# A change to a kernel

A Trainium2 kernel in Tile for eight cores. Each change is traced through the code before it is run; then its result is given, and at the end why.

## The reference

~~~python
import numpy as np
import jax
import jax.numpy as jnp
def _softmax(x, axis=-1):
    return jax.nn.softmax(x, axis=axis)
def _gelu(x):
    return jax.nn.gelu(x, approximate=True)
def _silu(x):
    return jax.nn.silu(x)
def _sigmoid(x):
    return jax.nn.sigmoid(x)
def _layernorm(x, axis=-1, eps=1e-05):
    m = jnp.mean(x, axis=axis, keepdims=True)
    v = jnp.var(x, axis=axis, keepdims=True)
    return (x - m) / jnp.sqrt(v + eps)
def _scatter_add(tgt, idx, src, axis=0):
    return tgt.at[idx].add(src)
def _segment_sum(src, seg, n):
    return jax.ops.segment_sum(src, seg, n)
kernel_name = 'mk_macaron_d1_jaxref_r8_bac1ad'
def setup_float32(seed: int=0):
    np.random.seed(seed)
    _w = jnp.asarray
    def _L0_attn_setup():
        import jax, jax.numpy as jnp
        import numpy as np
        N_HEADS = 16
        EPS = 1e-06
        key = jax.random.key(0)
        ks = jax.random.split(key, 10)
        B, T, D = (2, 256, 128)
        x = jax.random.normal(ks[0], (B, T, D), dtype=jnp.float32)
        norm_w = jnp.ones((D,), dtype=jnp.float32)
        bound = float(np.sqrt(6.0 / (D + D)))
        def lin(k):
            return jax.random.uniform(k, (D, D), dtype=jnp.float32, minval=-bound, maxval=bound)
        Wq, Wk, Wv, Wo = (lin(ks[1]), lin(ks[2]), lin(ks[3]), lin(ks[4]))
        bq = jnp.zeros((D,), dtype=jnp.float32)
        bk = jnp.zeros((D,), dtype=jnp.float32)
        bv = jnp.zeros((D,), dtype=jnp.float32)
        bo = jnp.zeros((D,), dtype=jnp.float32)
        return {'x': x, 'norm_w': norm_w, 'Wq': Wq, 'bq': bq, 'Wk': Wk, 'bk': bk, 'Wv': Wv, 'bv': bv, 'Wo': Wo, 'bo': bo}
    _L0_attn_in = _L0_attn_setup()
    def _L0_ffn_setup():
        import jax, jax.numpy as jnp
        import numpy as np
        D_MODEL = 128
        MLP_DIM = 512
        N_EXPERTS = 8
        B, T = (4, 128)
        key = jax.random.key(0)
        ks = jax.random.split(key, 7)
        scale_in = (1.0 / D_MODEL) ** 0.5
        scale_out = (1.0 / MLP_DIM) ** 0.5
        bound_g = (1.0 / D_MODEL) ** 0.5
        w_gate = jax.random.uniform(ks[0], (D_MODEL, N_EXPERTS), minval=-bound_g, maxval=bound_g, dtype=jnp.float32)
        b_gate = jax.random.uniform(ks[1], (N_EXPERTS,), minval=-bound_g, maxval=bound_g, dtype=jnp.float32)
        W1 = jax.random.uniform(ks[2], (N_EXPERTS, D_MODEL, MLP_DIM), minval=-scale_in, maxval=scale_in, dtype=jnp.float32)
        b1 = jnp.zeros((N_EXPERTS, MLP_DIM), dtype=jnp.float32)
        W2 = jax.random.uniform(ks[3], (N_EXPERTS, MLP_DIM, D_MODEL), minval=-scale_out, maxval=scale_out, dtype=jnp.float32)
        b2 = jnp.zeros((N_EXPERTS, D_MODEL), dtype=jnp.float32)
        x = jax.random.normal(ks[4], (B, T, D_MODEL), dtype=jnp.float32)
        return {'x': x, 'w_gate': w_gate, 'b_gate': b_gate, 'W1': W1, 'b1': b1, 'W2': W2, 'b2': b2}
    _L0_ffn_in = _L0_ffn_setup()
    _d = {'L0_attn_x': _L0_attn_in['x'], 'L0_attn_norm_w': _L0_attn_in['norm_w'], 'L0_attn_Wq': _L0_attn_in['Wq'], 'L0_attn_bq': _L0_attn_in['bq'], 'L0_attn_Wk': _L0_attn_in['Wk'], 'L0_attn_bk': _L0_attn_in['bk'], 'L0_attn_Wv': _L0_attn_in['Wv'], 'L0_attn_bv': _L0_attn_in['bv'], 'L0_attn_Wo': _L0_attn_in['Wo'], 'L0_attn_bo': _L0_attn_in['bo'], 'L0_ffn_w_gate': _L0_ffn_in['w_gate'], 'L0_ffn_b_gate': _L0_ffn_in['b_gate'], 'L0_ffn_W1': _L0_ffn_in['W1'], 'L0_ffn_b1': _L0_ffn_in['b1'], 'L0_ffn_W2': _L0_ffn_in['W2'], 'L0_ffn_b2': _L0_ffn_in['b2']}
    _x0 = _d['L0_attn_x']
    _d['L0_attn_x'] = jax.random.normal(jax.random.fold_in(jax.random.key(0), 1), (8, 256, 128), dtype=_x0.dtype)
    del _x0
    return _d
def reference_float32(L0_attn_x, L0_attn_norm_w, L0_attn_Wq, L0_attn_bq, L0_attn_Wk, L0_attn_bk, L0_attn_Wv, L0_attn_bv, L0_attn_Wo, L0_attn_bo, L0_ffn_w_gate, L0_ffn_b_gate, L0_ffn_W1, L0_ffn_b1, L0_ffn_W2, L0_ffn_b2):
    def _L0_attn_ref(x, norm_w, Wq, bq, Wk, bk, Wv, bv, Wo, bo):
        import jax, jax.numpy as jnp
        import numpy as np
        N_HEADS = 16
        EPS = 1e-06
        B, T, D = x.shape
        H = N_HEADS
        hd = D // H
        xn = x * jax.lax.rsqrt(jnp.mean(x * x, axis=-1, keepdims=True) + EPS) * norm_w
        q = (xn @ Wq.T + bq).reshape(B, T, H, hd).transpose(0, 2, 1, 3)
        k = (xn @ Wk.T + bk).reshape(B, T, H, hd).transpose(0, 2, 1, 3)
        v = (xn @ Wv.T + bv).reshape(B, T, H, hd).transpose(0, 2, 1, 3)
        scale = 1.0 / jnp.sqrt(jnp.asarray(hd, dtype=x.dtype))
        scores = jnp.einsum('bhqd,bhkd->bhqk', q, k) * scale
        causal = jnp.triu(jnp.ones((T, T), dtype=bool), k=1)
        scores = jnp.where(causal, jnp.asarray(-jnp.inf, dtype=scores.dtype), scores)
        attn = jax.nn.softmax(scores, axis=-1)
        out = jnp.einsum('bhqk,bhkd->bhqd', attn, v)
        out = out.transpose(0, 2, 1, 3).reshape(B, T, D)
        out = out @ Wo.T + bo
        return xn + out
    def _L0_ffn_ref(x, w_gate, b_gate, W1, b1, W2, b2):
        import jax, jax.numpy as jnp
        import numpy as np
        D_MODEL = 128
        MLP_DIM = 512
        N_EXPERTS = 8
        B, T = (4, 128)
        b, t, d = x.shape
        x_flat = x.reshape(b * t, d)
        logits = x_flat @ w_gate + b_gate
        probs = jax.nn.softmax(logits, axis=-1)
        route_p = jnp.max(probs, axis=-1)
        route_idx = jnp.argmax(probs, axis=-1)
        h = jnp.einsum('nd,edm->enm', x_flat, W1) + b1[:, None, :]
        h = jax.nn.relu(h)
        y = jnp.einsum('enm,emd->end', h, W2) + b2[:, None, :]
        n = b * t
        out = y[route_idx, jnp.arange(n)] * route_p[:, None]
        return out.reshape(b, t, d)
    x = L0_attn_x
    x = x + 0.5 * _L0_ffn_ref(_layernorm(x, axis=-1), L0_ffn_w_gate, L0_ffn_b_gate, L0_ffn_W1, L0_ffn_b1, L0_ffn_W2, L0_ffn_b2)
    x = x + _L0_attn_ref(_layernorm(x, axis=-1), L0_attn_norm_w, L0_attn_Wq, L0_attn_bq, L0_attn_Wk, L0_attn_bk, L0_attn_Wv, L0_attn_bv, L0_attn_Wo, L0_attn_bo)
    x = x + 0.5 * _L0_ffn_ref(_layernorm(x, axis=-1), L0_ffn_w_gate, L0_ffn_b_gate, L0_ffn_W1, L0_ffn_b1, L0_ffn_W2, L0_ffn_b2)
    return x
_drawn_inputs = setup_float32
def setup_float32(seed=0):
    import zlib
    import numpy as np
    out = dict(_drawn_inputs(seed))
    spreads = {'L0_attn_norm_w': (1.0, 0.2),
     'L0_attn_bq': (0.0, 0.8),
     'L0_attn_bk': (0.0, 0.8),
     'L0_attn_bv': (0.0, 0.1),
     'L0_attn_bo': (0.0, 0.1),
     'L0_ffn_b1': (0.0, 0.8),
     'L0_ffn_b2': (0.0, 0.424)}
    factors = {'L0_ffn_b_gate': 6.653}
    for name, (base, spread) in spreads.items():
        noise = np.random.default_rng([zlib.crc32(name.encode()), seed]).standard_normal(out[name].shape)
        drawn = base * np.exp(spread * noise) if base else spread * noise
        out[name] = jnp.asarray(drawn.astype(out[name].dtype))
    for name, factor in factors.items():
        out[name] = (out[name] * factor).astype(out[name].dtype)
    return out
def setup_inputs():
    return {k: jnp.asarray(v).astype(jnp.bfloat16) for k, v in setup_float32(0).items()}
def reference(**inputs):
    out = reference_float32(**{k: v.astype(jnp.float32) for k, v in inputs.items()})
    return jax.tree.map(lambda v: v.astype(jnp.bfloat16), out)
~~~

## The kernel

This version passes the check below. Lines that stand in the diff are not repeated here, as marked.

~~~python
# ... lines 1 to 26 stand in the diff
            return psA.tile(list(shape), dt, name=name, tag="A")
# ... lines 28 to 280 stand in the diff
        ffn(x2, mine, "b")
        every = const.tile([128, 8, 256], BF16, name="every")
        with tc.collective(replica_groups=[list(range(8))], shared_outs=[every[:]], sems=1) as cc:
# ... lines 284 to 289 stand in the diff
~~~

## The check

Each version is built for the chip and then run in the instruction-level simulator with its race detector on. The run must end, and the outputs must be finite and agree with the reference within bounds. A version can fail by a data race, a semaphore race, a deadlock, NaN or inf, wrong values, a read of memory that it has not written, or a refusal by the build. The simulator fills memory that was never written with NaN and refuses most reads of bytes that still belong to an earlier tile. Tile gives a tile its slot at its first write; tiles of one tag take their slots in the order in which the code first writes them, while other ready work may be reordered; a deadlock over slots is found when the kernel is built.

## Change 1, to the kernel above

~~~diff
--- before.py
+++ after.py
@@ -1,26 +1,26 @@
+import math
+from contextlib import ExitStack
 from concourse import mybir, masks
-import concourse.bass as bass
 FP32 = mybir.dt.float32
 BF16 = mybir.dt.bfloat16
-U32 = mybir.dt.uint32
+I32 = mybir.dt.int32
 ALU = mybir.AluOpType
 ACT = mybir.ActivationFunctionType
 AX = mybir.AxisListType
 E = 8
 H = 16
-NEG = -1.0e30
-DVE_EXPERTS = (1, 3, 5, 7)
+DVE_MT = (2, 1, 2, 1, 2, 1, 2, 1)
 def input_shard_spec():
     return {"L0_attn_x": (("core_a", "core_b", "hbm"), None, None)}
 def kernel(tc, ins, outs):
     nc = tc.nc
     out = outs[0]
     x_in = ins["L0_attn_x"]
-    from contextlib import ExitStack
-    with ExitStack() as es:
+    es = ExitStack()
+    with es:
         const = es.enter_context(tc.sbuf_pool(name="const", bufs=1))
-        work = es.enter_context(tc.sbuf_pool(name="work", bufs=2))
-        hpool = es.enter_context(tc.sbuf_pool(name="hp", bufs=3))
+        work = es.enter_context(tc.sbuf_pool(name="work", bufs=1))
+        hpool = es.enter_context(tc.sbuf_pool(name="hp", bufs=4))
         psA = es.enter_context(tc.psum_pool(name="psA", bufs=3))
         psB = es.enter_context(tc.psum_pool(name="psB", bufs=2))
         def A(name, shape=(128, 1024), dt=FP32):
@@ -28,253 +28,244 @@
         def B(name, shape=(128, 512), dt=FP32):
             return psB.tile(list(shape), dt, name=name, tag="B")
         xbf = const.tile([128, 2, 128], BF16, name="xbf")
-        nc.sync.dma_start(out=xbf[:], in_=x_in[0].rearrange("(t p) d -> p t d", p=128))
+        nc.sync.dma_start(out=xbf[:], in_=x_in[0].rearrange("(p t) d -> p t d", t=2))
         wg = const.tile([128, E], BF16, name="wg")
-        nc.sync.dma_start(out=wg[:], in_=ins["L0_ffn_w_gate"][:, :])
+        nc.scalar.dma_start(out=wg[:], in_=ins["L0_ffn_w_gate"][:, :])
         bg = const.tile([1, E], BF16, name="bg")
-        nc.sync.dma_start(out=bg[:], in_=ins["L0_ffn_b_gate"][:].rearrange("(o e) -> o e", o=1))
+        nc.scalar.dma_start(out=bg[:], in_=ins["L0_ffn_b_gate"][:].rearrange("(o e) -> o e", o=1))
         b1r = const.tile([E, 512], BF16, name="b1r")
-        nc.sync.dma_start(out=b1r[:], in_=ins["L0_ffn_b1"][:, :])
+        nc.gpsimd.dma_start(out=b1r[:], in_=ins["L0_ffn_b1"][:, :])
         b2r = const.tile([E, 128], BF16, name="b2r")
-        nc.sync.dma_start(out=b2r[:], in_=ins["L0_ffn_b2"][:, :])
+        nc.gpsimd.dma_start(out=b2r[:], in_=ins["L0_ffn_b2"][:, :])
         W1 = const.tile([128, E, 512], BF16, name="W1")
         W2 = const.tile([128, E, 4, 128], BF16, name="W2")
+        wqkvo = const.tile([128, 4, 128], BF16, name="wqkvo")
+        brow = const.tile([4, 128], BF16, name="brow")
+        nw = const.tile([128, 128], BF16, name="nw")
         for e in range(0, E, 2):
             nc.sync.dma_start(out=W1[:, e:e + 2, :], in_=ins["L0_ffn_W1"][e:e + 2].rearrange("e d m -> d e m"))
-            nc.gpsimd.dma_start(out=W2[:, e:e + 2], in_=ins["L0_ffn_W2"][e:e + 2].rearrange("e (p t) d -> p e t d", t=4))
-        wqkvo = const.tile([128, 4, 128], BF16, name="wqkvo")
+            nc.sync.dma_start(out=W2[:, e:e + 2], in_=ins["L0_ffn_W2"][e:e + 2].rearrange("e (p t) d -> p e t d", t=4))
+        for j, nm in enumerate(("bq", "bk", "bv", "bo")):
+            nc.gpsimd.dma_start(out=brow[j:j + 1, :], in_=ins["L0_attn_" + nm][:].rearrange("(o e) -> o e", o=1))
         for j, nm in enumerate(("Wq", "Wk", "Wv", "Wo")):
-            nc.sync.dma_start(out=wqkvo[:, j, :], in_=ins["L0_attn_" + nm][:, :])
-        brow = const.tile([1, 4, 128], BF16, name="brow")
-        for j, nm in enumerate(("bq", "bk", "bv", "bo")):
-            nc.sync.dma_start(out=brow[:, j, :], in_=ins["L0_attn_" + nm][:].rearrange("(o e) -> o e", o=1))
-        nw = const.tile([128, 128], BF16, name="nw")
-        nc.sync.dma_start(out=nw[:], in_=ins["L0_attn_norm_w"][:].rearrange("(o e) -> o e", o=1).to_broadcast([128, 128]))
+            nc.gpsimd.dma_start(out=wqkvo[:, j, :], in_=ins["L0_attn_" + nm][:, :])
+        nc.gpsimd.dma_start(out=nw[:], in_=ins["L0_attn_norm_w"][:].rearrange("(o e) -> o e", o=1).to_broadcast([128, 128]))
+        mhalf = const.tile([128, 2], FP32, name="mhalf")
+        nc.vector.memset(mhalf[:], -0.5)
         ident = const.tile([128, 128], BF16, name="ident")
-        masks.make_identity(nc, ident[:])
+        nc.gpsimd.memset(ident[:], 0.0)
+        nc.gpsimd.affine_select(out=ident[:], in_=ident[:], compare_op=ALU.not_equal, fill=1.0, base=0,
+                                pattern=[[-1, 128]], channel_multiplier=1)
         identf = const.tile([128, 128], FP32, name="identf")
-        nc.vector.tensor_copy(identf[:], ident[:])
-        ones = const.tile([1, 256], BF16, name="ones")
+        ones = const.tile([1, 128], BF16, name="ones")
         nc.vector.memset(ones[:], 1.0)
+        keep = const.tile([128, 128], BF16, name="keep")
+        nc.gpsimd.memset(keep[:], 1.0)
+        nc.gpsimd.affine_select(out=keep[:], in_=keep[:], compare_op=ALU.is_ge, fill=0.0, base=0,
+                                pattern=[[1, 128]], channel_multiplier=-1)
+        va = const.tile([128, 2, H, 9], BF16, name="va")
+        nc.gpsimd.memset(va[:], 1.0)
+        def rsqrt(var, eps, nm):
+            v = work.tile([128, 2], FP32, name="v" + nm)
+            r = work.tile([128, 2], FP32, name="r" + nm)
+            nc.vector.tensor_scalar(v[:], var, eps[0], eps[1], ALU.mult, ALU.add)
+            nc.gpsimd.tensor_tensor(r[:], v[:], mhalf[:], ALU.pow)
+            return r
+        def layer_stats(x32, eps, nm):
+            st = work.tile([128, 2, 6], FP32, name="st" + nm)
+            mv = work.tile([128, 2, 2], FP32, name="mv" + nm)
+            for t in range(2):
+                nc.vector.bn_stats(out=st[:, t, :], in_=x32[:, t, :])
+            for t in range(2):
+                nc.vector.bn_aggr(out=mv[:, t, :], in_=st[:, t, :])
+            return mv, rsqrt(mv[:, :, 1], eps, nm)
+        def transposed(src, nm, natural=False):
+            pt = B("pt" + nm, (128, 2, 128), BF16)
+            for t in range(2):
+                nc.tensor.transpose(pt[:, t, :], src[:, t, :], ident[:])
+            if natural:
+                xT = work.tile([128, 256], BF16, name="xN" + nm)
+                nc.vector.tensor_copy(xT[:].rearrange("d (p t) -> d t p", t=2), pt[:])
+                return xT
+            xT = work.tile([128, 2, 128], BF16, name="xT" + nm)
+            nc.vector.tensor_copy(xT[:], pt[:])
+            return xT
+        def ffn(x32, dst, nm, setup=None):
+            mv, rs = layer_stats(x32, (1.0, 1e-5), nm)
+            xn32 = work.tile([128, 2, 128], FP32, name="xn32" + nm)
+            hi = work.tile([128, 2, 128], BF16, name="hi" + nm)
+            lo = work.tile([128, 2, 128], BF16, name="lo" + nm)
+            for t in range(2):
+                nc.vector.tensor_scalar(hi[:, t, :], x32[:, t, :], mv[:, t, 0:1], rs[:, t:t + 1], ALU.subtract, ALU.mult)
+            xT = transposed(hi, nm)
+            for t in range(2):
+                nc.vector.tensor_scalar(xn32[:, t, :], x32[:, t, :], mv[:, t, 0:1], rs[:, t:t + 1], ALU.subtract, ALU.mult)
+            nc.gpsimd.tensor_sub(lo[:], xn32[:], hi[:])
+            if setup is not None:
+                b1T, nb1T, corr = setup()
+                ffn.consts = (b1T, nb1T, corr)
+            b1T, nb1T, corr = ffn.consts
+            def routing():
+                lT = transposed(lo, "l" + nm)
+                pg = B("pg" + nm, (128, 2, E))
+                for t in range(2):
+                    nc.tensor.matmul(pg[:, t, :], ones[:], bg[:], start=True, stop=False)
+                    nc.tensor.matmul(pg[:, t, :], xT[:, t, :], wg[:], start=False, stop=False)
+                    nc.tensor.matmul(pg[:, t, :], lT[:, t, :], wg[:], start=False, stop=True)
+                lg = work.tile([128, 2, E], FP32, name="lg" + nm)
+                nc.vector.tensor_copy(lg[:], pg[:])
+                mx = work.tile([128, 2, 8], FP32, name="mx" + nm)
+                ix = work.tile([128, 2, 8], mybir.dt.uint32, name="ix" + nm)
+                for t in range(2):
+                    nc.vector.max(mx[:, t, :], lg[:, t, :])
+                for t in range(2):
+                    nc.vector.max_index(ix[:, t, :], mx[:, t, :], lg[:, t, :])
+                ixf = work.tile([128, 2], FP32, name="ixf" + nm)
+                nc.vector.tensor_copy(ixf[:], ix[:, :, 0])
+                nmx = work.tile([128, 2], FP32, name="nmx" + nm)
+                nc.vector.tensor_scalar(nmx[:], mx[:, :, 0], -1.0, math.log(2.0), ALU.mult, ALU.add)
+                se = work.tile([128, 2], FP32, name="se" + nm)
+                ex = work.tile([128, 2, E], FP32, name="ex" + nm)
+                for t in range(2):
+                    nc.scalar.activation(ex[:, t, :], lg[:, t, :], ACT.Exp, bias=nmx[:, t:t + 1], accum_out=se[:, t:t + 1])
+                hp = work.tile([128, 2], FP32, name="hp" + nm)
+                nc.vector.reciprocal(hp[:], se[:])
+                w = work.tile([128, 2, E], FP32, name="w" + nm)
+                for t in range(2):
+                    nc.vector.tensor_scalar(w[:, t, :], iota8[:], ixf[:, t:t + 1], hp[:, t:t + 1], ALU.is_equal, ALU.mult)
+                po = B("po" + nm, (E, 2, 128))
+                for t in range(2):
+                    nc.tensor.transpose(po[:, t, :], w[:, t, :], identf[:])
+                wT = work.tile([E, 2, 128], FP32, name="wT" + nm)
+                nc.scalar.copy(wT[:], po[:])
+                return w, wT
+            acc = work.tile([128, 2, 128], FP32, name="acc" + nm)
+            hs = [None] * E
+            w = wT = None
+            for s in range(E + 2):
+                if s < E:
+                    e = s
+                    ph = A("ph%d" % e + nm, (128, 4, 256))
+                    for mt in range(4):
+                        nc.tensor.matmul(ph[:, mt, :], W1[:, e, mt::4], xT[:].rearrange("p t c -> p (t c)"), start=True, stop=True)
+                    h = hpool.tile([128, 4, 256], BF16, name="h%d" % e + nm, tag="h")
+                    n = DVE_MT[e]
+                    for mt in range(n, 4):
+                        nc.scalar.activation(h[:, mt, :], ph[:, mt, :], ACT.Relu, bias=b1T[:, e, mt:mt + 1])
+                    nc.vector.tensor_tensor(h[:, 0:n, :], ph[:, 0:n, :], nb1T[:, e, 0:n].unsqueeze(2).to_broadcast([128, n, 256]), ALU.max)
+                    hs[e] = h
+                if s == 1:
+                    w, wT = routing()
+                    pc = B("pcr" + nm, (128, 2, 128))
+                    for t in range(2):
+                        nc.tensor.matmul(pc[:, t, :], wT[:, t, :], corr[:], start=True, stop=True)
+                    nc.vector.tensor_tensor(acc[:], pc[:], x32[:], ALU.add)
+                if s >= 2:
+                    e = s - 2
+                    py = B("py%d" % e + nm, (128, 2, 128))
+                    for t in range(2):
+                        for mt in range(4):
+                            nc.tensor.matmul(py[:, t, :], hs[e][:, mt, t * 128:t * 128 + 128], W2[:, e, mt, :], start=(mt == 0), stop=(mt == 3))
+                    for t in range(2):
+                        o = dst if e == E - 1 else acc
+                        nc.vector.scalar_tensor_tensor(o[:, t, :], py[:, t, :], w[:, t, e:e + 1], acc[:, t, :], ALU.mult, ALU.add)
         iota8 = const.tile([128, E], FP32, name="iota8")
-        nc.gpsimd.iota(iota8[:], pattern=[[1, E]], base=0, channel_multiplier=0, allow_small_or_imprecise_dtypes=True)
-        Cm = const.tile([128, E, 128], BF16, name="Cm")
-        for e in range(E):
-            nc.vector.tensor_scalar(Cm[:, e, :], ident[:], float(e + 1), -1.0, ALU.mult, ALU.add)
-        mq = const.tile([128, 384], BF16, name="mq")
-        mk = const.tile([128, 384], BF16, name="mk")
-        for m, pat, cm in ((mq, -1, 1), (mk, 1, -1)):
-            nc.gpsimd.memset(m[:], 0.0)
-            for c0 in (0, 256):
-                nc.gpsimd.affine_select(out=m[:, c0:c0 + 128], in_=m[:, c0:c0 + 128], compare_op=ALU.is_ge,
-                                        fill=NEG, base=0, pattern=[[pat, 128]], channel_multiplier=cm)
-        WqkT = const.tile([128, 2, H, 32], BF16, name="WqkT")
-        nc.gpsimd.memset(WqkT[:], 0.0)
-        bqk = const.tile([1, 2, H, 32], BF16, name="bqk")
-        nc.gpsimd.memset(bqk[:], 0.0)
-        nc.vector.tensor_copy(bqk[:, :, :, 0:8], brow[:, 0:2, :].rearrange("o j (h d) -> o j h d", d=8))
-        nc.vector.memset(bqk[:, 1, :, 8:9], 1.0)
-        WvoT = const.tile([128, 2, 128], BF16, name="WvoT")
-        pw = B("pw", (128, 4, 128), BF16)
+        def setup_ffn():
+            nc.gpsimd.iota(iota8[:], pattern=[[1, E]], base=0, channel_multiplier=0, allow_small_or_imprecise_dtypes=True)
+            nc.gpsimd.tensor_copy(identf[:], ident[:])
+            pb = A("pb", (128, 4, E), BF16)
+            for mt in range(4):
+                nc.tensor.transpose(pb[:, mt, :], b1r[:, mt::4], ident[0:E, 0:E])
+            b1T = const.tile([128, E, 4], FP32, name="b1T")
+            nc.vector.tensor_copy(b1T[:].rearrange("p e t -> p t e"), pb[:])
+            nb1T = const.tile([128, E, 4], FP32, name="nb1T")
+            nc.vector.tensor_scalar_mul(nb1T[:], b1T[:], -1.0)
+            Z = const.tile([128, E, 2, E], BF16, name="Z")
+            nc.gpsimd.memset(Z[:], 0.0)
+            for e in range(E):
+                nc.gpsimd.tensor_copy(Z[:, e, 0:DVE_MT[e], e], b1T[:, e, 0:DVE_MT[e]])
+            corr = const.tile([E, 128], FP32, name="corr")
+            pc = A("pc", (E, 128))
+            k = [(e, mt) for e in range(E) for mt in range(DVE_MT[e])]
+            for n, (e, mt) in enumerate(k):
+                nc.tensor.matmul(pc[:], Z[:, e, mt, :], W2[:, e, mt, :], start=(n == 0), stop=(n == len(k) - 1))
+            nc.vector.tensor_tensor(corr[:], pc[:], b2r[:], ALU.add)
+            return b1T, nb1T, corr
+        x1 = const.tile([128, 2, 128], FP32, name="x1")
+        ffn(xbf, x1, "a", setup_ffn)
+        pw = A("pw", (128, 4, 128), BF16)
         for j in range(4):
             nc.tensor.transpose(pw[:, j, :], wqkvo[:, j, :], ident[:])
-        nc.vector.tensor_copy(WqkT[:, :, :, 0:8], pw[:, 0:2, :].rearrange("p j (h d) -> p j h d", d=8))
-        nc.vector.tensor_copy(WvoT[:], pw[:, 2:4, :])
-        pb = B("pb", (128, 4, E), BF16)
-        for mt in range(4):
-            nc.tensor.transpose(pb[:, mt, :], b1r[:, mt::4], ident[0:E, 0:E])
-        b1T = const.tile([128, E, 4], FP32, name="b1T")
-        nc.vector.tensor_copy(b1T[:].rearrange("p e t -> p t e"), pb[:])
-        nb1T = const.tile([128, E, 4], FP32, name="nb1T")
-        nc.vector.tensor_scalar_mul(nb1T[:], b1T[:], -1.0)
-        Z = const.tile([128, E, 4, E], BF16, name="Z")
-        for e in range(E):
-            src = nb1T if e in DVE_EXPERTS else b1T
-            nc.vector.tensor_scalar(Z[:, e], src[:, e, :].unsqueeze(2).to_broadcast([128, 4, E]), 0.0, -1.0, ALU.max, ALU.mult)
-            if e in DVE_EXPERTS:
-                nc.vector.tensor_copy(Z[:, e, :, e], b1T[:, e, :])
-            else:
-                nc.vector.memset(Z[:, e, :, e], 0.0)
-        corr = const.tile([E, 128], FP32, name="corr")
-        pc = B("pc", (E, 128))
-        for e in range(E):
-            for mt in range(4):
-                nc.tensor.matmul(pc[:], Z[:, e, mt, :], W2[:, e, mt, :], start=(e == 0 and mt == 0), stop=(e == E - 1 and mt == 3))
-        nc.vector.tensor_tensor(corr[:], pc[:], b2r[:], ALU.add)
-        def layer_stats(x32, scale, eps, nm):
-            st = work.tile([128, 2, 6], FP32, name="st" + nm)
-            mv = work.tile([128, 2, 2], FP32, name="mv" + nm)
-            for t in range(2):
-                nc.vector.bn_stats(out=st[:, t, :], in_=x32[:, t, :])
-                nc.vector.bn_aggr(out=mv[:, t, :], in_=st[:, t, :])
-            rs = work.tile([128, 2], FP32, name="rs" + nm)
-            epst = const.tile([128, 1], FP32, name="eps" + nm)
-            nc.gpsimd.memset(epst[:], eps)
-            nc.scalar.activation(rs[:], mv[:, :, 1], ACT.Ln, bias=epst[:], scale=scale)
-            nc.scalar.activation(rs[:], rs[:], ACT.Exp, scale=-0.5)
-            return mv, rs
-        def ffn(x32, dst, nm):
-            mv, rs = layer_stats(x32, 1.0, 1e-5, nm)
-            xn32 = work.tile([128, 2, 128], FP32, name="xn32" + nm)
-            hl = work.tile([128, 2, 2, 128], BF16, name="hl" + nm)
-            for t in range(2):
-                nc.vector.tensor_scalar(xn32[:, t, :], x32[:, t, :], mv[:, t, 0:1], rs[:, t:t + 1], ALU.subtract, ALU.mult)
-            nc.vector.tensor_copy(hl[:, 0], xn32[:])
-            nc.vector.tensor_sub(hl[:, 1], xn32[:], hl[:, 0])
-            pt = B("pt" + nm, (128, 2, 2, 128), BF16)
-            for j in range(2):
-                for t in range(2):
-                    nc.tensor.transpose(pt[:, j, t, :], hl[:, j, t, :], ident[:])
-            xT = work.tile([128, 2, 2, 128], BF16, name="xT" + nm)
-            nc.vector.tensor_copy(xT[:], pt[:])
-            pg = B("pg" + nm, (128, 2, E))
-            for t in range(2):
-                nc.tensor.matmul(pg[:, t, :], ones[:, 0:128], bg[:], start=True, stop=False)
-                nc.tensor.matmul(pg[:, t, :], xT[:, 0, t, :], wg[:], start=False, stop=False)
-                nc.tensor.matmul(pg[:, t, :], xT[:, 1, t, :], wg[:], start=False, stop=True)
-            lg = work.tile([128, 2, E], FP32, name="lg" + nm)
-            nc.vector.tensor_copy(lg[:], pg[:])
-            mx = work.tile([128, 2, 8], FP32, name="mx" + nm)
-            ix = work.tile([128, 2, 8], U32, name="ix" + nm)
-            D = work.tile([128, 2, E, 128], BF16, name="D" + nm)
-            oh = work.tile([128, 2, E], FP32, name="oh" + nm)
-            ixf = work.tile([128, 2], FP32, name="ixf" + nm)
-            for t in range(2):
-                nc.vector.max(mx[:, t, :], lg[:, t, :])
-                nc.vector.max_index(ix[:, t, :], mx[:, t, :], lg[:, t, :])
-            nc.vector.tensor_copy(ixf[:], ix[:, :, 0])
-            for t in range(2):
-                nc.vector.tensor_scalar(D[:, t], Cm[:], ixf[:, t:t + 1], None, ALU.is_equal)
-            pxm = []
-            xm = work.tile([128, E, 2, 128], BF16, name="xm" + nm)
-            for half in range(2):
-                p = A("pxm%d" % half + nm, (128, 4, 2, 128))
-                p = p[:].rearrange("p a b c -> p (a b c)").rearrange("p (t e c) -> p t e c", t=2, e=4)
-                for t in range(2):
-                    nc.tensor.matmul(p[:, t], hl[:, 0, t, :], D[:, t, half * 4:half * 4 + 4, :], start=True, stop=True)
-                    o = xm[:, half * 4:half * 4 + 4, t, :]
-                    if t == 0:
-                        nc.vector.tensor_copy(o, p[:, t])
-                    else:
-                        nc.scalar.copy(o, p[:, t])
-            for t in range(2):
-                nc.vector.tensor_scalar(oh[:, t, :], iota8[:], ixf[:, t:t + 1], None, ALU.is_equal)
-            nmx = work.tile([128, 2], FP32, name="nmx" + nm)
-            nc.vector.tensor_scalar_mul(nmx[:], mx[:, :, 0], -1.0)
-            se = work.tile([128, 2], FP32, name="se" + nm)
-            ex = work.tile([128, E], FP32, name="ex" + nm)
-            for t in range(2):
-                nc.scalar.activation(ex[:], lg[:, t, :], ACT.Exp, bias=nmx[:, t:t + 1], accum_out=se[:, t:t + 1])
-            hp = work.tile([128, 2], FP32, name="hp" + nm)
-            nc.vector.reciprocal(hp[:], se[:])
-            nc.vector.tensor_scalar_mul(hp[:], hp[:], 0.5)
-            po = B("po" + nm, (E, 2, 128))
-            for t in range(2):
-                nc.tensor.transpose(po[:, t, :], oh[:, t, :], identf[:])
-            ohT = work.tile([E, 2, 128], FP32, name="ohT" + nm)
-            nc.scalar.copy(ohT[:], po[:])
-            py = B("py" + nm, (128, 2, 128))
-            for t in range(2):
-                nc.tensor.matmul(py[:, t, :], ohT[:, t, :], corr[:], start=(t == 0), stop=False, skip_group_check=True)
-            for e in range(E):
-                ph = A("ph%d" % e + nm, (128, 4, 256))
-                for mt in range(4):
-                    nc.tensor.matmul(ph[:, mt, :], W1[:, e, mt::4], xm[:, e].rearrange("p t c -> p (t c)"), start=True, stop=True)
-                h = hpool.tile([128, 4, 256], BF16, name="h", tag="h")
-                if e in DVE_EXPERTS:
-                    nc.vector.tensor_tensor(h[:], ph[:], nb1T[:, e, :].unsqueeze(2).to_broadcast([128, 4, 256]), ALU.max)
-                else:
-                    for mt in range(4):
-                        nc.scalar.activation(h[:, mt, :], ph[:, mt, :], ACT.Relu, bias=b1T[:, e, mt:mt + 1])
-                for mt in range(4):
-                    for t in range(2):
-                        nc.tensor.matmul(py[:, t, :], h[:, mt, t * 128:t * 128 + 128], W2[:, e, mt, :], start=False,
-                                         stop=(e == E - 1 and mt == 3), skip_group_check=True)
-            for t in range(2):
-                nc.vector.scalar_tensor_tensor(dst[:, t, :], py[:, t, :], hp[:, t:t + 1], x32[:, t, :], ALU.mult, ALU.add)
-        x1 = const.tile([128, 2, 128], FP32, name="x1")
-        ffn(xbf, x1, "a")
-        mv, rs = layer_stats(x1, 1.0 + 1e-6, 1e-11, "m")
+        WT = const.tile([128, 4, 128], BF16, name="WT")
+        nc.vector.tensor_copy(WT[:], pw[:])
+        pbr = A("pbr", (128, 4), BF16)
+        nc.tensor.transpose(pbr[:], brow[:], ident[0:4, 0:4])
+        bcol = const.tile([128, 4], FP32, name="bcol")
+        nc.vector.tensor_copy(bcol[:], pbr[:])
+        bcolb = const.tile([128, 4], BF16, name="bcolb")
+        nc.vector.tensor_copy(bcolb[:], pbr[:])
+        pbo = A("pbo", (1, 128))
+        nc.tensor.matmul(pbo[:], bcolb[:, 2:3], WT[:, 3, :], start=True, stop=False)
+        nc.tensor.matmul(pbo[:], bcolb[:, 3:4], ident[:], start=False, stop=True)
+        bo = const.tile([1, 2, 128], BF16, name="bo")
+        nc.vector.tensor_copy(bo[:, 0, :], pbo[:])
+        nc.vector.tensor_tensor(bo[:, 1, :], pbo[:], bo[:, 0, :], ALU.subtract)
+        jm = const.tile([128, 4], FP32, name="jm")
+        nc.vector.tensor_reduce(jm[:], ident[:].rearrange("p (i j d) -> p j i d", i=4, j=4), AX.XY, ALU.add)
+        mv, rs = layer_stats(x1, (1.0 + 1e-6, 1e-11), "m")
         xa32 = work.tile([128, 2, 128], FP32, name="xa32")
+        xc = work.tile([128, 2, 128], FP32, name="xc")
         xab = work.tile([128, 2, 128], BF16, name="xab")
         for t in range(2):
-            nc.vector.tensor_scalar(xa32[:, t, :], x1[:, t, :], mv[:, t, 0:1], rs[:, t:t + 1], ALU.subtract, ALU.mult)
-        nc.vector.tensor_tensor(xa32[:], xa32[:], nw[:].unsqueeze(1).to_broadcast([128, 2, 128]), ALU.mult)
-        nc.vector.tensor_copy(xab[:], xa32[:])
+            nc.vector.tensor_scalar(xc[:, t, :], x1[:, t, :], mv[:, t, 0:1], rs[:, t:t + 1], ALU.subtract, ALU.mult)
+            nc.vector.tensor_tensor(xab[:, t, :], xc[:, t, :], nw[:], ALU.mult)
+        nat = transposed(xab, "xa", natural=True)
         res = work.tile([128, 2, 128], FP32, name="res")
+        for t in range(2):
+            nc.gpsimd.tensor_tensor(xa32[:, t, :], xc[:, t, :], nw[:], ALU.mult)
         nc.gpsimd.tensor_add(res[:], x1[:], xa32[:])
-        pt = B("pxaT", (128, 2, 128), BF16)
-        for t in range(2):
-            nc.tensor.transpose(pt[:, t, :], xab[:, t, :], ident[:])
-        xaT = work.tile([128, 256], BF16, name="xaT")
-        nc.vector.tensor_copy(xaT[:], pt[:].rearrange("p t c -> p (t c)"))
-        qT = const.tile([128, 4, 256], BF16, name="qT")
-        kT = const.tile([128, 4, 256], BF16, name="kT")
-        qa = const.tile([128, 4, 256], BF16, name="qa")
-        for j, dstT in ((1, kT), (0, qT)):
-            pq = A("pqk%d" % j, (128, 4, 256))
-            for g in range(4):
-                nc.tensor.matmul(pq[:, g, :], bqk[:, j, 4 * g:4 * g + 4, :].rearrange("o h c -> o (h c)"), ones[:], start=True, stop=False)
-                nc.tensor.matmul(pq[:, g, :], WqkT[:, j, 4 * g:4 * g + 4, :].rearrange("p h c -> p (h c)"), xaT[:], start=False, stop=True)
-            if j == 0:
-                nc.scalar.mul(dstT[:], pq[:], 8.0 ** -0.5)
-            else:
-                nc.vector.tensor_copy(dstT[:], pq[:])
-        va = const.tile([128, 2, H, 9], BF16, name="va")
-        nc.gpsimd.memset(va[:], 1.0)
+        qT = const.tile([128, 256], BF16, name="qT")
+        kT = const.tile([128, 256], BF16, name="kT")
+        kz = const.tile([128, 4, 256], BF16, name="kz")
+        pk = B("pk", (128, 2, 256))
+        nc.tensor.matmul(pk[:, 1, :], WT[:, 1, :], nat[:], start=True, stop=True)
+        nc.tensor.matmul(pk[:, 0, :], WT[:, 0, :], nat[:], start=True, stop=True)
+        nc.vector.tensor_scalar(kT[:], pk[:, 1, :], bcol[:, 1:2], None, ALU.add)
+        nc.vector.tensor_scalar(qT[:], pk[:, 0, :], bcol[:, 0:1], 8.0 ** -0.5, ALU.add, ALU.mult)
+        for j in range(4):
+            nc.vector.tensor_scalar(kz[:, j, :], kT[:], jm[:, j:j + 1], None, ALU.mult)
         pv = B("pv", (128, 2, 128))
-        for t in range(2):
-            nc.tensor.matmul(pv[:, t, :], ones[:, 0:128], brow[:, 2, :], start=True, stop=False)
-            nc.tensor.matmul(pv[:, t, :], xaT[:, t * 128:t * 128 + 128], WvoT[:, 0, :], start=False, stop=True)
-        for t in range(2):
-            nc.vector.tensor_copy(va[:, t, :, 0:8], pv[:, t, :].rearrange("p (h d) -> p h d", d=8))
-        M = const.tile([128, 2, 4, 4, 32], BF16, name="M")
-        nc.gpsimd.memset(M[:], 0.0)
+        for kt in range(2):
+            nc.tensor.matmul(pv[:, kt, :], nat[:, 128 * kt:128 * kt + 128], WT[:, 2, :], start=True, stop=True)
+        nc.vector.tensor_copy(va[:, :, :, 0:8], pv[:].rearrange("p t (h d) -> p t h d", d=8))
         po = B("pO", (128, 2, H, 9))
-        for g in range(4):
+        for j in range(4):
             for pr in range(2):
-                s = A("s%d%d" % (g, pr), (128, 2, 512))
+                s = A("st%d%d" % (j, pr), (128, 2, 512))
                 for ii in range(2):
-                    i = 2 * pr + ii
-                    r = slice(32 * i, 32 * i + 32)
-                    nc.tensor.matmul(s[:, ii, 0:384], ident[:], mq[:], start=True, stop=False)
-                    nc.tensor.matmul(s[:, ii, 0:128], qT[r, g, 0:128], kT[r, g, 0:128], start=False, stop=False)
-                    nc.tensor.matmul(s[:, ii, 128:384], qT[r, g, 128:256], kT[r, g, 0:256], start=False, stop=True)
-                nc.vector.tensor_reduce(M[:, 0, g, 2 * pr:2 * pr + 2, 8], s[:, :, 0:128], AX.X, ALU.max, negate=True)
-                nc.vector.tensor_reduce(M[:, 1, g, 2 * pr:2 * pr + 2, 8], s[:, :, 128:384], AX.X, ALU.max, negate=True)
-            pm = A("pm%d" % g, (128, 256))
-            for t in range(2):
-                nc.tensor.matmul(pm[:, t * 128:t * 128 + 128], M[:, t, g].rearrange("p i c -> p (i c)"), ident[:], start=True, stop=True)
-            nc.vector.tensor_tensor(qa[:, g, :], pm[:, 0:256], qT[:, g, :], ALU.add)
-            for pr in range(2):
-                s = A("st%d%d" % (g, pr), (128, 2, 512))
+                    r = slice(32 * (2 * pr + ii), 32 * (2 * pr + ii) + 32)
+                    nc.tensor.matmul(s[:, ii, 0:256], kz[r, j, 0:128], qT[r, 0:256], start=True, stop=True)
+                    nc.tensor.matmul(s[:, ii, 256:384], kz[r, j, 128:256], qT[r, 128:256], start=True, stop=True)
+                P = hpool.tile([128, 2, 3, 128], BF16, name="P%d%d" % (j, pr), tag="P")
+                nc.scalar.activation(P[:].rearrange("p a b c -> p a (b c)"), s[:, :, 0:384], ACT.Exp)
+                nc.vector.tensor_tensor(P[:, :, 0:3:2, :], P[:, :, 0:3:2, :], keep[:].unsqueeze(1).unsqueeze(1).to_broadcast([128, 2, 2, 128]), ALU.mult)
                 for ii in range(2):
-                    i = 2 * pr + ii
-                    r = slice(32 * i, 32 * i + 32)
-                    nc.tensor.matmul(s[:, ii, 0:384], ident[:], mk[:], start=True, stop=False)
-                    nc.tensor.matmul(s[:, ii, 0:256], kT[r, g, 0:128], qa[r, g, 0:256], start=False, stop=False)
-                    nc.tensor.matmul(s[:, ii, 256:384], kT[r, g, 128:256], qa[r, g, 128:256], start=False, stop=True)
-                P = hpool.tile([128, 2, 384], BF16, name="P", tag="P")
-                nc.scalar.activation(P[:], s[:, :, 0:384], ACT.Exp)
-                for ii in range(2):
-                    h = 4 * g + 2 * pr + ii
-                    nc.tensor.matmul(po[:, 0, h, :], P[:, ii, 0:128], va[:, 0, h, :], start=True, stop=True)
-                    nc.tensor.matmul(po[:, 1, h, :], P[:, ii, 128:256], va[:, 0, h, :], start=True, stop=False)
-                    nc.tensor.matmul(po[:, 1, h, :], P[:, ii, 256:384], va[:, 1, h, :], start=False, stop=True)
+                    h = 4 * (2 * pr + ii) + j
+                    nc.tensor.matmul(po[:, 0, h, :], P[:, ii, 0, :], va[:, 0, h, :], start=True, stop=True)
+                    nc.tensor.matmul(po[:, 1, h, :], P[:, ii, 1, :], va[:, 0, h, :], start=True, stop=False)
+                    nc.tensor.matmul(po[:, 1, h, :], P[:, ii, 2, :], va[:, 1, h, :], start=False, stop=True)
         rec = work.tile([128, 2, H], FP32, name="rec")
         nc.vector.reciprocal(rec[:], po[:, :, :, 8])
         ob = work.tile([128, 2, H, 8], BF16, name="ob")
         for t in range(2):
             nc.vector.tensor_tensor(ob[:, t], po[:, t, :, 0:8], rec[:, t, :].unsqueeze(2).to_broadcast([128, H, 8]), ALU.mult)
-        pt = B("poT", (128, 2, 128), BF16)
-        for t in range(2):
-            nc.tensor.transpose(pt[:, t, :], ob[:, t].rearrange("p h d -> p (h d)"), ident[:])
-        oT = work.tile([128, 2, 128], BF16, name="oT")
-        nc.vector.tensor_copy(oT[:], pt[:])
+        oT = transposed(ob[:].rearrange("p t h d -> p t (h d)"), "o")
         pp = B("pp", (128, 2, 128))
-        for t in range(2):
-            nc.tensor.matmul(pp[:, t, :], ones[:, 0:128], brow[:, 3, :], start=True, stop=False)
-            nc.tensor.matmul(pp[:, t, :], oT[:, t, :], WvoT[:, 1, :], start=False, stop=True)
+        onat = oT[:].rearrange("d q p -> d (q p)")
+        for t in range(2):
+            nc.tensor.matmul(pp[:, t, :], ones[:], bo[:, 0, :], start=True, stop=False)
+            nc.tensor.matmul(pp[:, t, :], ones[:], bo[:, 1, :], start=False, stop=False)
+            nc.tensor.matmul(pp[:, t, :], onat[:, t::2], WT[:, 3, :], start=False, stop=True)
         x2 = const.tile([128, 2, 128], FP32, name="x2")
         nc.vector.tensor_tensor(x2[:], pp[:], res[:], ALU.add)
         mine = const.tile([128, 2, 128], BF16, name="mine")
@@ -284,6 +275,5 @@
             (recv,) = cc.sems
             cc.remote_dma_broadcast_einops(every[:], mine[:].rearrange("p t d -> p (t d)"), remote_sem=recv, repeat="R p f -> S p R f")
             cc.wait_inc(recv, 16, acquire=[every[:]])
-        for r in range(8):
-            nc.sync.dma_start(out=out[r].rearrange("(t p) d -> p t d", p=128),
-                              in_=every[:, r, :].rearrange("p (t d) -> p t d", t=2))
+        for k, eng in ((0, nc.sync), (4, nc.scalar)):
+            eng.dma_start(out=out[k:k + 4].rearrange("r (p t) d -> p r (t d)", t=2), in_=every[:, k:k + 4, :])
~~~

### Trace

1. Hunks in diff order.
   - Imports and constants: `bass`, `U32`, `NEG` go; `math`, `I32`, `DVE_MT` come.
   - Pools: `work` bufs 2→1, `hp` bufs 3→4; psA (3) and psB (2) unchanged.
   - Loads: `xbf` becomes `"(p t) d -> p t d"`, issuing queues move, `brow` becomes [4,128].
   - Constants: `ident` by affine_select, new `mhalf`, `keep`; `ones` [1,128].
   - FFN: one-hot masking of each expert's inputs replaced by all experts on unmasked `xT`, weighted into `acc`; tag h, A, B; `Z` [128,8,2,8].
   - Attention: unpadded q/k, `kz` masked per j, no max subtraction, `keep` after exp, v bias folded into `bo`.
   - Output: two DMAs, sync and scalar.

2. Names. Are removed names still read? `bass`, `NEG` and `Cm` appear in no remaining line; `max_index` uses `mybir.dt.uint32`. `iota8` is assigned before `ffn(xbf, x1, "a", setup_ffn)` runs. `ffn.consts` is set in the first call and read in the second. `work` gets "v"+"a" = "va" while const has "va": do equal names clash? The old kernel named sixteen tiles "h", and these two are in different pools, so no.

3. `work` bufs=1. If tags followed the Python variable, `xT` and `lT`, both made as `xT` in `transposed`, would share one slot and `pg` would need both: a cycle. The tiles carry explicit names, "xTa" and "xTla", so the reading is that each name is its own tag. The printed lines do not fully prove this; a small risk remains. Under names, no `work` name repeats across calls ("a", "m", "b", "la", "lb", "xa", "o").

4. PSUM space. A's largest is [128,4,256] FP32 = 4 KiB = 2 banks, ×3 = 6. B's largest is `pk` [128,2,256] FP32 = 2 KiB, ×2 = 2. Total 8, which fits.

5. Slots in the FFN. B order: pta, ptla, pga, poa, pcra, py0..py7. Each is evacuated by an instruction that needs no later B tile. A order: pb, pc, ph0, ph1...; `pc` waits for W2 and Z, neither of which needs `ph`. For h: at s=0 h0; at s=2 h2 is written before py0, so h0,h1,h2 are live; at s=7 h5,h6,h7; s=9 reads h7. Three live of four slots. In attention `pO` holds one B slot; ptxa, pk and pv have earlier readers, pto and pp come after. No cycle.

6. Layout. `xbf[p,t]` is token 2p+t. FFN is per token, and `hs[e][:, mt, t*128:...]` matches `xT` flattened as (t c). For attention, `xT[:].rearrange("d (p t) -> d t p")` puts token 2p+t at column 2p+t, so `nat` is natural order. `ob` is natural; `onat[:, t::2]` picks tokens 2p+t, matching `res` and `x2`. The output uses `"r (p t) d -> p r (t d)"` against `every[p, r, (t d)]`: same order.

7. Expert arithmetic. ACT mts give relu(ph+b1). DVE mts give max(ph,-b1) = relu(ph+b1)-b1, so b1·W2 over those mts is owed. `Z[:, e, 0:DVE_MT[e], e]` holds b1T for exactly those, zeros elsewhere; e=0 has mt 0,1, e=1 has mt 0, e=7 has mt 0. `k` has 12 entries, with start at n=0 and stop at n=11. Adding `b2r` gives `corr`. W1 column `mt::4` and W2 `(p t)` both use m=4p+mt.

8. Router weight. se = Σexp(lg-max+ln 2) = 2Σ, so hp = 0.5·p, and `w` carries the 0.5. `wT` and `corr` are both FP32. acc = x32 + w·corr, then each e adds py·w; e=7 writes `dst` and reads `acc`. Right value.

9. Bank sharing in `ph`. With n=1, DVE reads mt 0 and ACT reads mt 1, both in the first bank. Does that collide? The Trainium skill's PSUM page makes two readers on one bank and quadrant an error. Tile's bank tracker serializes same-bank pairs of different engines within a tensor, so these reads are ordered. `pk`'s halves, with DVE reading half 1 as PE writes half 0, are covered likewise.

10. Accumulation. In `py`, t=1 starts in the same bank as t=0; the clear affects only bits, and t=0 has stopped. TensorE pairs in one bank of one tensor keep queue order, so the t=1 start does not slip inside the t=0 group. `po` groups: t=0 complete, then t=1 start and stop consecutively. `pg`, `pc`, `pbo`, `pp` likewise.

11. Score row tiles. `kz[r, j, ...]` and `qT[r, ...]` both start at 32i, K=32. The Trainium skill's PSUM page warns that different row tiles must not write one bank at once. ii=0 and ii=1 are different 2 KiB banks of `s`; the two matmuls within one ii share a row tile. For slot reuse, tile 0 is (j0,pr0) and tile 3 is (j1,pr1), separated by the Exp read. No conflict.

12. Head indexing. Partition 32i+8j+d is head 4i+j. `jm[p,j]` sums `ident` over i,d: 1 when (p//8)%4==j. First trip j=0, pr=0, ii=0: head 0; middle j=2, pr=0, ii=1: head 6, partitions 48-55; last j=3, pr=1, ii=1: head 15, partitions 120-127. `h = 4*(2*pr+ii)+j` agrees. The other 24 rows of `kz` are zero.

13. Mask and exp. `keep[k,q]` is q-k>=0. P blocks 0 and 2 are the diagonal blocks, selected by `0:3:2`; block 1 is keys 0-127 for queries 128-255, unmasked. Without max subtraction could exp overflow? Each q and k component has variance near 1.6, so scores have spread near 1.6-2; extremes around ten to fifteen stay far inside FP32 and bf16 range. The sum comes from column 8 of `va`, set to 1.0 by the memset and left alone by the `0:8` copy. Columns 0:384 of `s` are all written.

14. Biases. q,k add `bcol` from the [4,128] transpose, an even count of 2-byte outputs. attn rows sum to one, so bv contributes Wo·bv; `pbo` forms bv·WoT + bo, split into hi and lo in `bo` [1,2,128]. `ones` [1,128] is lhsT. `scale` multiplies after the bias in `qT`, as the reference does.

15. Legality. The Pool additions touch SBUF only. Each DVE instruction has at most one PSUM tensor: `pbo` minus `bo`, `pc` plus `x32`, `py` with `acc`. Pointer scalars are FP32 pairs. `gpsimd.tensor_tensor(..., ALU.pow)` computes (var·a+b)^-0.5 on positive values; the Trainium skill does not say whether Pool takes pow, so it stays a residual doubt, not a finding. (1+1e-6)·var+1e-11 is the composed layernorm and RMS.

16. Remaining writers. `identf` is written in `setup_ffn` before `routing`; `mhalf` precedes `layer_stats`; the `brow` rows 0..3 are all loaded. `mine` gets both t from e=7 before the broadcast. The scalar-queue output reads `every` after `acquire=[every[:]]`, which orders every later reader of that tile.

17. No fault was met. The riskiest new access is the shared-bank reading of `ph` at n=1, closed by the same-bank serialization of step 9; next is pow on Pool and the tag reading of step 3. The forecast is a pass.

Verdict before the run: it passes the check (chance of passing: 84 in 100).

### Result

The version passed the check.

## Why change 1 passed

A near version gave wrong values:

~~~text
AssertionError: relative error 1.182515e-01 > 2e-2
assert 0.11825147732182857 < 0.02
~~~

From that version to this one:

~~~diff
--- before.py
+++ after.py
@@ -1,2 +1,3 @@
+import math
 from contextlib import ExitStack
 from concourse import mybir, masks
@@ -123,5 +124,5 @@
                 nc.vector.tensor_copy(ixf[:], ix[:, :, 0])
                 nmx = work.tile([128, 2], FP32, name="nmx" + nm)
-                nc.vector.tensor_scalar_mul(nmx[:], mx[:, :, 0], -1.0)
+                nc.vector.tensor_scalar(nmx[:], mx[:, :, 0], -1.0, math.log(2.0), ALU.mult, ALU.add)
                 se = work.tile([128, 2], FP32, name="se" + nm)
                 ex = work.tile([128, 2, E], FP32, name="ex" + nm)
~~~

The place that could most easily have broken is the factor 0.5 on the FFN branch. The old kernel applied it with `nc.vector.tensor_scalar_mul(hp[:], hp[:], 0.5)`, a line the change deletes. The new code has no 0.5 multiply; the factor sits in the exponent's bias, `nc.vector.tensor_scalar(nmx[:], mx[:, :, 0], -1.0, math.log(2.0), ALU.mult, ALU.add)`. The bias is ln 2 - max, so `accum_out=se[:, t:t + 1]` gathers 2·Σexp(lg - max), and `nc.vector.reciprocal(hp[:], se[:])` yields half the top probability. `hp` then scales `w`, and `w` scales both `py` and, through `wT`, the `corr` term, so one line halves the whole branch, as the reference's `x + 0.5 * _L0_ffn_ref(...)` asks.

Apart from `import math`, the near version differs only there: its bias is `nc.vector.tensor_scalar_mul(nmx[:], mx[:, :, 0], -1.0)`, so `se` is Σexp and `hp` the full probability. Both FFN branches come out at twice their weight; the message reports no race, NaN or deadlock, and the run ends with `relative error 1.182515e-01 > 2e-2`. The rule comes from the code: here the scale is folded into the softmax denominator, and the exp bias is the only line that carries it.

The trace in hindsight. The forecast was right. Step 8 decided it: "se = Σexp(lg-max+ln 2) = 2Σ, so hp = 0.5·p", the very line the near version lacks, though step 17 ranked the `ph` banks, `pow` and the tags as riskier. Recounts agree: 12 `corr` matmuls, 6+2 banks, three live `h` slots, heads 0, 6 and 15. Step 3 rested on a guess about tags, which the pass settles, since a deadlock over slots is found when the kernel is built; step 15 left `pow` on Pool open, and the pass settles that for the build and simulator, not for the chip. Step 13's range of exponents was an estimate; the run shows finite, agreeing outputs for these inputs only.

To carry over. When a change deletes an explicit scale such as the 0.5 on `hp`, find the line that now carries it, here ln 2 in the exp bias, and check that it reaches every term the old scale covered.
